# A change to a kernel

A Trainium2 kernel in Tile for eight cores. Each change is traced through the code before it is run; then its result is given, and at the end why.

## The inputs

From the reference program:

~~~python
kernel_name = 'mk_adaln_d1_jaxref_r8_93625d'
~~~

The reference program's inputs, by name, type and shape, before any split over the cores:

~~~text
L0_attn_x: bfloat16 [4, 512, 512]
L0_attn_wq_a: bfloat16 [128, 512]
L0_attn_q_a_ln_w: bfloat16 [128]
L0_attn_wq_b: bfloat16 [4096, 128]
L0_attn_wkv_a: bfloat16 [96, 512]
L0_attn_kv_a_ln_w: bfloat16 [32]
L0_attn_wkv_b: bfloat16 [6144, 32]
L0_attn_wo: bfloat16 [512, 4096]
L0_ffn_w_gate: bfloat16 [1376, 512]
L0_ffn_w_up: bfloat16 [1376, 512]
L0_ffn_w_down: bfloat16 [512, 1376]
L0_c: bfloat16 [4, 512]
L0_wmod: bfloat16 [512, 3072]
~~~

## The kernel

This version passes the check below.

~~~python
import contextlib
import math
import ml_dtypes
import numpy as np
import concourse.bass as bass
import concourse.tile as tile
from concourse import mybir
BF = mybir.dt.bfloat16
F32 = mybir.dt.float32
F16 = mybir.dt.float16
ALU = mybir.AluOpType
AF = mybir.ActivationFunctionType
AX = mybir.AxisListType
P = 128
NCORES = 8
GROUPS = [list(range(8))]
BATCH = ("core_a", "core_b")
ALL = ("core_a", "core_b", "hbm")
SCALE = 128 ** -0.5 * (0.1 * math.log(128.0) + 1.0) ** 2
NEG = -1e30
NI = 1376
IC = 172
def input_shard_spec():
    return {
        "L0_attn_x": (BATCH, None, None),
        "L0_c": (BATCH, None),
        "L0_attn_wq_b": (ALL, None),
        "L0_attn_wkv_b": (ALL, None),
        "L0_attn_wo": (None, ALL),
        "L0_ffn_w_gate": (ALL, None),
        "L0_ffn_w_up": (ALL, None),
        "L0_ffn_w_down": (ALL, None),
    }
def _slots(p):
    return [3 - p, p, 1 - p, 2 - 2 * p]
def _tables():
    dim, base, factor = 64, 10000.0, 128.0
    def corr(r):
        return dim * math.log(1024 / (r * 2 * math.pi)) / (2 * math.log(base))
    low = max(math.floor(corr(32.0)), 0)
    high = min(math.ceil(corr(1.0)), dim - 1)
    hi = high + 0.001 if low == high else float(high)
    ramp = np.clip((np.arange(dim // 2, dtype=np.float32) - low) / (hi - low), 0.0, 1.0)
    keep = 1.0 - ramp
    extra = 1.0 / base ** (np.arange(0, dim, 2, dtype=np.float32) / dim)
    inv = extra / factor * (1.0 - keep) + extra * keep
    f = np.outer(np.arange(512, dtype=np.float32), inv)
    cos, sin = np.cos(f).astype(np.float32), np.sin(f).astype(np.float32)
    tk = np.zeros((2, P, 4, 2, 32), np.float32)
    tq = np.zeros((2, P, 2, 2, 256), np.float32)
    for p in range(2):
        for s, t in enumerate(_slots(p)):
            tk[p, :, s, 0] = cos[t * P:(t + 1) * P]
            tk[p, :, s, 1] = sin[t * P:(t + 1) * P]
            if s < 2:
                c = np.repeat(cos[t * P:(t + 1) * P].T, 4, axis=0)
                d = np.repeat(sin[t * P:(t + 1) * P].T, 4, axis=0)
                for j in range(2):
                    tq[p, :, 0, j, s * P:(s + 1) * P] = c
                    tq[p, :, 1, j, s * P:(s + 1) * P] = d
    cst = np.zeros((P, 448), np.float32)
    cst[:, 0:128] = np.eye(P)
    q, k = np.arange(P)[:, None], np.arange(P)[None, :]
    cst[:, 128:256] = np.where(k <= q, 0.0, NEG)
    cst[:, 320:448] = np.where(k <= q, 0.0, NEG).T
    for i in range(32):
        cst[64 + 2 * i, 256 + i] = 1.0
        cst[64 + 2 * i + 1, 256 + 32 + i] = 1.0
    bf = ml_dtypes.bfloat16
    return (tk.reshape(2 * P, 256), tq.astype(np.float16).reshape(2 * P, 1024), cst.astype(bf),
            np.eye(P, dtype=np.float16))
def kernel(tc: tile.TileContext, ins: dict, outs: list) -> None:
    nc = tc.nc
    out = outs[0]
    x, c, wmod = ins["L0_attn_x"], ins["L0_c"], ins["L0_wmod"]
    wqa, wkva = ins["L0_attn_wq_a"], ins["L0_attn_wkv_a"]
    wqb, wkvb, wo = ins["L0_attn_wq_b"], ins["L0_attn_wkv_b"], ins["L0_attn_wo"]
    wg, wu, wd = ins["L0_ffn_w_gate"], ins["L0_ffn_w_up"], ins["L0_ffn_w_down"]
    tk_np, tq_np, cst_np, idh_np = _tables()
    tk_d = nc.inline_tensor(tk_np, name="tabk")
    tq_d = nc.inline_tensor(tq_np, name="tabq")
    cst_d = nc.inline_tensor(cst_np, name="tabc")
    idh_d = nc.inline_tensor(idh_np, name="tabi")
    par = nc.partition_id() % 2
    with contextlib.ExitStack() as ctx:
        wp = ctx.enter_context(tc.sbuf_pool(name="w", bufs=1))
        work = ctx.enter_context(tc.sbuf_pool(name="work", bufs=3))
        pmm = ctx.enter_context(tc.psum_pool(name="pmm", bufs=3))
        pst = ctx.enter_context(tc.psum_pool(name="pst", bufs=3))
        pac = ctx.enter_context(tc.psum_pool(name="pac", bufs=2))
        def mm(shape, dt=F32):
            return pmm.tile(shape, dt, tag="mm", name="mm")
        def st(shape, dt=F32):
            return pst.tile(shape, dt, tag="st", name="st")
        def ac(shape, dt=F32):
            return pac.tile(shape, dt, tag="acc", name="acc")
        def W(shape, dt, name):
            return wp.tile(shape, dt, name=name)
        xs = W([P, 4, 512], BF, "xs")
        cst = W([P, 448], BF, "cst")
        idh = W([P, P], F16, "idh")
        wqkv = W([P, 2, 512], BF, "wqkv")
        cT = W([P, 4], BF, "cT")
        wmt = {}
        wmp = ctx.enter_context(tc.sbuf_pool(name="wmp", bufs=4))
        one = ctx.enter_context(tc.sbuf_pool(name="one", bufs=1))
        def load_wm(i, eng):
            wmt[i] = wmp.tile([P, 4, 512], BF, tag="wm", name="wm")
            eng.dma_start(out=wmt[i][:], in_=wmv[:, :, 512 * i:512 * i + 512])
        wmv = wmod[:, :].rearrange("(k p) n -> p k n", p=P)
        wq_sb = W([P, 4, 128], BF, "wq_sb")
        wk_sb = W([64, 4, 32], BF, "wk_sb")
        wv_sb = W([P, 4, 32], BF, "wv_sb")
        kvb = wkvb[:, :].rearrange("(h d) r -> d h r", d=192)
        tk = W([P, 4, 64], F32, "tk")
        tq = W([P, 2, 512], F16, "tq")
        qlwB = W([P, P], BF, "qlwB")
        kvw = W([P, 32], BF, "kvw")
        wo_sb = W([P, 4, 512], BF, "wo_sb")
        wgu = W([86, 2, 2, 512], BF, "wgu")
        wd_sb = W([64, NI], BF, "wd_sb")
        offs = [(3 - par), par, (1 - par), (2 - par * 2)]
        load_wm(1, nc.sync)
        nc.scalar.dma_start(out=cT[:], in_=c[0, :].rearrange("(k p) -> p k", p=P))
        nc.scalar.dma_start(out=cst[:], in_=cst_d[:, :])
        for s in range(4):
            nc.sync.dma_start(out=xs[:, s, :], in_=x[0, bass.ds(offs[s] * P, P), :])
        load_wm(0, nc.sync)
        nc.scalar.dma_start(out=wqkv[:, 0, :], in_=wqa[:, :])
        nc.scalar.dma_start(out=wqkv[0:96, 1, :], in_=wkva[:, :])
        nc.scalar.dma_start(out=wq_sb[:], in_=wqb[:, :].rearrange("(h d) q -> d h q", d=P))
        nc.scalar.dma_start(out=wk_sb[:], in_=kvb[0:64])
        nc.gpsimd.dma_start(out=idh[:], in_=idh_d[:, :])
        nc.gpsimd.dma_start(out=qlwB[:], in_=ins["L0_attn_q_a_ln_w"][:].rearrange("(o r) -> o r", o=1).broadcast_to([P, P]))
        nc.gpsimd.dma_start(out=kvw[:], in_=ins["L0_attn_kv_a_ln_w"][:].rearrange("(o r) -> o r", o=1).broadcast_to([P, 32]))
        nc.sync.dma_start(out=tq[:].rearrange("p a b -> p (a b)"), in_=tq_d[bass.ds(par * P, P), :])
        nc.sync.dma_start(out=tk[:].rearrange("p a b -> p (a b)"), in_=tk_d[bass.ds(par * P, P), :])
        warm = W([P, 1], F32, "warm")
        nc.vector.memset(warm[:], 0.0)
        nc.scalar.activation(warm[:], warm[:], AF.Exp)
        ident = cst[:, 0:128]
        maskn = cst[:, 128:256]
        maskT = cst[:, 320:448]
        ones32 = W([P, P], F32, "ones32")
        nc.gpsimd.memset(ones32[:], 1.0)
        eps5 = W([P, 1], F32, "eps5")
        nc.vector.memset(eps5[:], 1e-5)
        ones16 = W([P, P], F16, "ones16")
        nc.gpsimd.memset(ones16[:], 1.0)
        nmx = [W([P, P], F16, f"nmx{i}") for i in range(2)]
        for t in nmx:
            nc.gpsimd.memset(t[:], 0.0)
        early = tc.manual_schedule(engines={mybir.EngineType.Pool})
        early.__enter__()
        e = W([P, 4], F32, "silu_e")
        nc.scalar.activation(e[:], cT[:], AF.Exp, scale=-1.0)
        nc.vector.tensor_scalar(e[:], e[:], 1.0, None, ALU.add)
        nc.vector.reciprocal(e[:], e[:])
        nc.vector.tensor_tensor(e[:], cT[:], e[:], ALU.mult)
        scH = W([P, 2, 4], BF, "scH")
        nc.vector.tensor_copy(scH[:, 0], e[:])
        nc.vector.tensor_tensor(scH[:, 1], e[:], scH[:, 0], ALU.subtract)
        def modcol(i):
            ps = mm([P, 4])
            for m in range(4):
                for k in range(8):
                    nc.tensor.matmul(ps[:, m:m + 1], wmt[i][:, k % 4, P * m:P * (m + 1)], scH[:, k // 4, k % 4:k % 4 + 1],
                                     start=(k == 0), stop=(k == 7))
            return ps
        wT = W([P, 4, 224], BF, "wT")
        ps = mm([P, 4, 96], BF)
        for k in range(4):
            nc.tensor.transpose(ps[:, k, :], wqkv[0:96, 1, P * k:P * (k + 1)], ident[0:96, 0:96])
        nc.scalar.copy(wT[:, :, 0:96], ps[:])
        ps = mm([P, 4, 128], BF)
        for k in range(4):
            nc.tensor.transpose(ps[:, k, :], wqkv[:, 0, P * k:P * (k + 1)], ident)
        nc.scalar.copy(wT[:, :, 96:224], ps[:])
        mv = W([P, 4, 2], F32, "mv")
        xT = W([P, 4, 512], BF, "xT")
        for s in range(4):
            bs = work.tile([P, 6], F32, tag="bs", name="bs")
            nc.vector.bn_stats(bs[:], xs[:, s, :])
            nc.vector.bn_aggr(mv[:, s, :], bs[:])
            ps = mm([P, 4, P], BF)
            for k in range(4):
                nc.tensor.transpose(ps[:, k, :], xs[:, s, P * k:P * (k + 1)], ident)
            nc.scalar.copy(xT[:, :, P * s:P * (s + 1)], ps[:])
        wcat = W([P, 3, 32, 4], F16, "wcat")
        ps = mm([P, 4, 32])
        ps2 = mm([P, 2, 4, 32])
        for h in range(4):
            nc.tensor.matmul(ps[:, h, :], wq_sb[0:64, h, :], wk_sb[:, h, :], start=True, stop=True)
        for h in range(4):
            nc.tensor.matmul(ps2[:, :, h, :], wq_sb[64:128, h, :], cst[64:128, 256:320], start=True, stop=True)
        nc.scalar.copy(wcat[:, 0].rearrange("p r h -> p h r"), ps[:])
        nc.vector.tensor_copy(wcat[:, 1:3].rearrange("p j r h -> p j h r"), ps2[:])
        wq_all = W([P, 8, 384], F16, "wq_all")
        with tc.collective(replica_groups=GROUPS, shared_outs=[wq_all[:]], sems=1) as cc:
            inc = cc.remote_dma_broadcast_einops(wq_all[:], wcat[:].rearrange("p j r h -> p (j r h)"), remote_sem=cc.sems[0], repeat="R p f -> S p R f")
            cc.wait_inc(cc.sems[0], inc, acquire=[wq_all[:]])
        nc.gpsimd.dma_start(out=wgu[:, 0], in_=wg[:, :].rearrange("(a p) n -> p a n", p=86))
        nc.gpsimd.dma_start(out=wgu[:, 1], in_=wu[:, :].rearrange("(a p) n -> p a n", p=86))
        nc.gpsimd.dma_start(out=wd_sb[:], in_=wd[:, :])
        nc.gpsimd.dma_start(out=wv_sb[:], in_=kvb[64:192])
        nc.gpsimd.dma_start(out=wo_sb[:], in_=wo[:, :].rearrange("(b p) n -> p b n", p=P))
        for i in (2, 5, 3, 4):
            load_wm(i, nc.gpsimd)
        ca = W([P, 4], F32, "ca")
        sca = W([P, 4, 2], F16, "sca")
        ps = modcol(1)
        nc.vector.tensor_scalar(ca[:], ps[:], 1.0, None, ALU.add)
        wS = W([P, 4, 224], F16, "wS")
        for k in range(4):
            nc.vector.tensor_scalar(wS[:, k, :], wT[:, k, :], ca[:, k:k + 1], None, ALU.mult)
        nc.vector.tensor_scalar(sca[:, :, 0], ca[:], -1.0, None, ALU.mult)
        v5 = W([P, 4], F32, "v5")
        nc.vector.tensor_scalar(v5[:], mv[:, :, 1], 1e-5, None, ALU.add)
        ep = W([P, 4], F32, "ep")
        nc.vector.tensor_scalar(ep[:], v5[:], 1e-6, None, ALU.mult)
        stt = W([P, 4, 2], F16, "stt")
        nc.vector.tensor_copy(stt[:, :, 0], mv[:, :, 0])
        r1 = W([P, 4], F32, "r1")
        sd = W([P, 4], F32, "sd")
        nc.scalar.activation(sd[:], mv[:, :, 1], AF.Sqrt, bias=eps5[:])
        nc.vector.reciprocal(r1[:], sd[:])
        nc.vector.tensor_copy(stt[:, :, 1], sd[:])
        nc.vector.tensor_tensor(tk[:], tk[:], r1[:].unsqueeze(2).to_broadcast([P, 4, 64]), ALU.mult)
        augT = W([2, 4, P], F16, "augT")
        ps = mm([2, 4, P], F16)
        for s in range(4):
            nc.tensor.transpose(ps[:, s, :], stt[:, s, :], idh[:])
        nc.vector.tensor_copy(augT[:], ps[:])
        psq = st([P, 2, P])
        psk = st([P, 4, 96])
        parts = [(psq[:, s, :], s, 96, 224) for s in range(2)] + [(psk[:, s, :], s, 0, 96) for s in range(4)]
        for dst, s, lo, hi in parts:
            for k in range(4):
                nc.tensor.matmul(dst, xT[:, k, P * s:P * (s + 1)], wS[:, k, lo:hi], start=(k == 0 and s == 0), stop=False, skip_group_check=True)
        ps = modcol(0)
        nc.vector.tensor_copy(sca[:, :, 1], ps[:])
        augW = W([2, 224], F16, "augW")
        ps = mm([2, 224])
        for k in range(4):
            nc.tensor.matmul(ps[:], sca[:, k, :], wT[:, k, :], start=(k == 0), stop=(k == 3))
        nc.vector.tensor_copy(augW[:], ps[:])
        for dst, s, lo, hi in parts:
            nc.tensor.matmul(dst, augT[:, s, :], augW[:, lo:hi], start=False, stop=True, skip_group_check=True)
        rr = W([P, 6], F32, "rr")
        junk = W([P, 3, P], F32, "junk")
        ss = W([P, 6], F32, "ss")
        jk4 = junk[:, 2].rearrange("p (s r) -> p s r", r=32)
        for s in range(2):
            nc.scalar.activation(junk[:, s], psq[:, s, :], AF.Square, accum_out=ss[:, s:s + 1])
        nc.scalar.activation(jk4, psk[:, :, 0:32], AF.Square)
        nc.vector.tensor_reduce(ss[:, 2:6], jk4, AX.X, ALU.add)
        nc.vector.scalar_tensor_tensor(rr[:, 0:2], ss[:, 0:2], 1.0 / 128, ep[:, 0:2], ALU.mult, ALU.add)
        nc.vector.scalar_tensor_tensor(rr[:, 2:6], ss[:, 2:6], 1.0 / 32, ep[:], ALU.mult, ALU.add)
        rs6 = W([P, 6], F32, "rs6")
        nc.scalar.activation(rs6[:], rr[:], AF.Sqrt)
        nc.vector.reciprocal(rr[:], rs6[:])
        nc.scalar.activation(warm[:], rs6[:, 0:1], AF.Exp, scale=-1.0)
        qn = W([P, 2, P], F16, "qn")
        qlT = W([P, 256], F16, "qlT")
        ps = mm([P, 2, P], F16)
        for s in range(2):
            nc.vector.scalar_tensor_tensor(qn[:, s, :], psq[:, s, :], rr[:, s:s + 1], qlwB[:], ALU.mult, ALU.mult)
            nc.tensor.transpose(ps[:, s, :], qn[:, s, :], idh[:])
        nc.vector.tensor_copy(qlT[:], ps[:].rearrange("p a b -> p (a b)"))
        Q = wp.tile([P, 32, 256], F16, tag="Qo", name="Q")
        def qproj(g):
            p1 = mm([P, 2, 256])
            for j in range(2):
                nc.tensor.matmul(p1[:, j, :], wq_all[:, g, P * (j + 1):P * (j + 2)], qlT[:], start=True, stop=True)
            ab = work.tile([P, 3, 256], F16, tag="ab", name="ab")
            nc.scalar.copy(ab[:, 0:2], p1[:])
            p2 = mm([P, 256])
            nc.tensor.matmul(p2[:], wq_all[:, g, 0:P], qlT[:], start=True, stop=True)
            nc.scalar.copy(ab[:, 2], p2[:])
            nc.sync.dma_start(out=Q[0:32, 4 * g:4 * g + 4, :], in_=ab[:, 2, :])
            u = work.tile([P, 2, 256], F16, tag="u", name="u")
            v = work.tile([P, 2, 256], F16, tag="v", name="v")
            nc.vector.tensor_tensor(u[:].rearrange("p a b -> p (a b)"), ab[:, 0:2].rearrange("p a b -> p (a b)"), tq[:, 0, :], ALU.mult)
            nc.vector.tensor_tensor(v[:].rearrange("p a b -> p (a b)"), ab[:, 0:2].rearrange("p a b -> p (a b)"), tq[:, 1, :], ALU.mult)
            rp = work.tile([P, 2, 256], F16, tag="rp", name="rp")
            nc.vector.tensor_tensor(rp[:, 0], u[:, 0], v[:, 1], ALU.subtract)
            nc.sync.dma_start(out=Q[32:64, 4 * g:4 * g + 4, :], in_=rp[:, 0, :])
            nc.vector.tensor_tensor(rp[:, 1], u[:, 1], v[:, 0], ALU.add)
            nc.sync.dma_start(out=Q[64:96, 4 * g:4 * g + 4, :], in_=rp[:, 1, :])
        qproj(0)
        kvaug = W([P, 4, 33], F16, "kvaug")
        kcat = W([P, 4, 97], F16, "kcat")
        nc.gpsimd.memset(kvaug[:, :, 32:33], 1.0)
        nc.gpsimd.memset(kcat[:, :, 96:97], 1.0)
        tkv = tk[:].rearrange("p s (a f) -> p s a f", a=2)
        kpe = psk[:, :, 32:96].rearrange("p s (f t) -> p s f t", t=2)
        ra = W([P, 4, 4, 32], F32, "ra")
        nc.vector.tensor_tensor(ra[:, 0], kpe[:, :, :, 0], tkv[:, :, 0, :], ALU.mult)
        nc.vector.tensor_tensor(ra[:, 1], kpe[:, :, :, 1], tkv[:, :, 1, :], ALU.mult)
        nc.vector.tensor_tensor(ra[:, 2], kpe[:, :, :, 1], tkv[:, :, 0, :], ALU.mult)
        nc.vector.tensor_tensor(ra[:, 3], kpe[:, :, :, 0], tkv[:, :, 1, :], ALU.mult)
        nc.vector.tensor_tensor(kcat[:, :, 32:64], ra[:, 0], ra[:, 1], ALU.subtract)
        nc.vector.tensor_tensor(kcat[:, :, 64:96], ra[:, 2], ra[:, 3], ALU.add)
        for s in range(4):
            nc.vector.scalar_tensor_tensor(kvaug[:, s, 0:32], psk[:, s, 0:32], rr[:, 2 + s:3 + s], kvw[:], ALU.mult, ALU.mult)
        nc.vector.tensor_copy(kcat[:, :, 0:32], kvaug[:, :, 0:32])
        KT = W([97, 4, P], F16, "KT")
        ps = mm([97, 4, P], F16)
        for s in range(4):
            nc.tensor.transpose(ps[:, s, :], kcat[:, s, :], idh[:])
        nc.scalar.copy(KT[:], ps[:])
        early.__exit__(None, None, None)
        O = W([P, 2, 32, 32], F16, "O")
        OT = W([P, 8, 256], F16, "OT")
        held = {}
        def s_items(g):
            nm = nmx[g % 2]
            nv = nm[:, 0:8].rearrange("p (h t) -> p h t", t=2)
            def one_head(h):
                ps = mm([P, 384])
                H = 4 * g + h
                nc.tensor.matmul(ps[:], Q[0:96, H, 0:P], KT[0:96, 0:3, :].rearrange("p a b -> p (a b)"), start=True, stop=False, skip_group_check=True)
                nc.tensor.matmul(ps[:, 0:P], ident, maskn, start=False, stop=True, skip_group_check=True)
                nc.vector.tensor_reduce(nv[:, h, 0:1], ps[:], AX.X, ALU.max, negate=True)
            def second():
                ps = mm([P, 4, P])
                for h in range(4):
                    nc.tensor.matmul(ps[:, h, :], Q[0:96, 4 * g + h, P:256], KT[0:96, 1, :], start=(h == 0), stop=False, skip_group_check=True)
                nc.tensor.matmul(ps[:], ident, maskn.unsqueeze(1).to_broadcast([P, 4, P]), start=False, stop=True, skip_group_check=True)
                nc.vector.tensor_reduce(nv[:, :, 1], ps[:], AX.X, ALU.max, negate=True)
            def last():
                ps = mm([P, 4, P])
                for h in range(4):
                    nc.tensor.matmul(ps[:, h, :], Q[0:96, 4 * g + h, bass.ds(par * P, P)], KT[0:96, 3, :], start=True, stop=True, skip_group_check=True)
                mw = work.tile([P, 4, 1], F16, tag="mw", name="mw")
                nc.vector.tensor_reduce(mw[:, :, 0], ps[:], AX.X, ALU.max, negate=True)
                nc.vector.tensor_tensor(nv[:, :, bass.ds(par, 1)], nv[:, :, bass.ds(par, 1)], mw[:], ALU.min)
            return [lambda h=h: one_head(h) for h in range(4)] + [second, last]
        def nm_row(g):
            pt = ac([P, P], F16)
            nc.tensor.transpose(pt[:], nmx[g % 2][:], idh[:])
            nT = work.tile([8, P], F16, tag="nT", name="nT")
            nc.scalar.copy(nT[:], pt[0:8, :])
            nc.sync.dma_start(out=Q[96:97, 4 * g:4 * g + 4, :], in_=nT[:])
        def e_items(g):
            G = slice(4 * g, 4 * g + 4)
            e0 = work.tile([P, 4, P], F16, tag="e0", name="e0")
            e1 = work.tile([P, 4, 2, P], F16, tag="e1", name="e1")
            e2 = work.tile([P, 4, P], F16, tag="e2", name="e2")
            e3 = work.tile([P, 4, P], F16, tag="e3", name="e3")
            held[g] = (e0, e1, e2, e3)
            def diag():
                p = st([P, 512])
                nc.tensor.matmul(p[:], KT[:, 0, :], Q[0:97, G, 0:P], start=True, stop=False)
                nc.tensor.matmul(p[:], ident, maskT.unsqueeze(1).to_broadcast([P, 4, P]), start=False, stop=True)
                nc.scalar.activation(e0[:].rearrange("p a b -> p (a b)"), p[:], AF.Exp, scale=SCALE)
            def full():
                p = st([P, 512])
                nc.tensor.matmul(p[:], KT[:, 2, :], Q[0:97, G, 0:P], start=True, stop=True)
                nc.scalar.activation(e2[:].rearrange("p a b -> p (a b)"), p[:], AF.Exp, scale=SCALE)
            def both(j):
                p = st([P, 512])
                nc.tensor.matmul(p[:], KT[:, 1, :], Q[0:97, 4 * g + 2 * j:4 * g + 2 * j + 2, :], start=True, stop=False)
                nc.tensor.matmul(p[:].rearrange("p (h t q) -> p h t q", h=2, t=2)[:, :, 1, :], ident, maskT.unsqueeze(1).to_broadcast([P, 2, P]), start=False, stop=True)
                nc.scalar.activation(e1[:, 2 * j:2 * j + 2].rearrange("p a b c -> p (a b c)"), p[:], AF.Exp, scale=SCALE)
            def last():
                p = st([P, 512])
                nc.tensor.matmul(p[:], KT[:, 3, :], Q[0:97, G, bass.ds(par * P, P)], start=True, stop=True)
                nc.scalar.activation(e3[:].rearrange("p a b -> p (a b)"), p[:], AF.Exp, scale=SCALE)
            return [diag, full, lambda: both(0), lambda: both(1), last]
        def avp(g):
            e0, e1, e2, e3 = held.pop(g)
            acc = ac([P, 4, 2, 33])
            for h in range(4):
                nc.tensor.matmul(acc[:, h, bass.ds(par, 1), :], e3[:, h, :], kvaug[:, 3, :], start=True, stop=False, skip_group_check=True)
                nc.tensor.matmul(acc[:, h, 0, :], e0[:, h, :], kvaug[:, 0, :], start=False, stop=False, skip_group_check=True)
                nc.tensor.matmul(acc[:, h, 0, :], e1[:, h, 0, :], kvaug[:, 1, :], start=False, stop=False, skip_group_check=True)
                nc.tensor.matmul(acc[:, h, 0, :], e2[:, h, :], kvaug[:, 2, :], start=False, stop=False, skip_group_check=True)
                nc.tensor.matmul(acc[:, h, 1, :], e1[:, h, 1, :], kvaug[:, 1, :], start=False, stop=True, skip_group_check=True)
            av = acc[:].rearrange("p h t r -> p t h r")
            rec = work.tile([P, 2, 4, 1], F32, tag="rec", name="rec")
            nc.vector.reciprocal(rec[:], av[:, :, :, 32:33])
            nc.vector.tensor_tensor(O[:, :, 4 * g:4 * g + 4, :], av[:, :, :, 0:32], rec[:].to_broadcast([P, 2, 4, 32]), ALU.mult)
        def o_t(g):
            pt = ac([P, 2, P], F16)
            for t in range(2):
                nc.tensor.transpose(pt[:, t, :], O[:, t, 4 * g:4 * g + 4, :].rearrange("p a b -> p (a b)"), idh[:])
            nc.scalar.copy(OT[:, g, :], pt[:].rearrange("p a b -> p (a b)"))
        asum = W([P, 4], F32, "asum")
        aall = W([P, 8, 4], F32, "aall")
        scl = W([P, 4], F32, "scl")
        thr = W([P, 2, 4], F32, "thr")
        s3 = W([P, 1], F32, "s3")
        wvo_all = W([P, 8, 512], F16, "wvo_all")
        tgu = W([P, 2, 4, IC], BF, "tgu")
        td = W([P, 11, 64], BF, "td")
        gu_all = W([P, 2, 4, 8, IC], BF, "gu_all")
        d_all = W([P, 8, 704], BF, "d_all")
        def prep_sums():
            nc.gpsimd.memset(asum[:], 0.0)
            jk = one.tile([86, NI], BF, tag="g1", name="jk")
            nc.scalar.activation(jk[:, 0:1024], wgu[:, 0].rearrange("p a n -> p (a n)"), AF.Abs, accum_out=asum[0:86, 0:1])
            nc.scalar.activation(jk[:, 0:1024], wgu[:, 1].rearrange("p a n -> p (a n)"), AF.Abs, accum_out=asum[0:86, 1:2])
            nc.scalar.activation(jk[0:64, :], wd_sb[:], AF.Abs, accum_out=asum[0:64, 2:3])
            with tc.collective(replica_groups=GROUPS, shared_outs=[aall[:]], sems=1, stream="a") as cc:
                inc = cc.remote_dma_broadcast_einops(aall[:], asum[:], remote_sem=cc.sems[0], repeat="R p f -> S p R f")
                cc.wait_inc(cc.sems[0], inc, acquire=[aall[:]])
        def prep_thr():
            ps = ac([P, 8, 4])
            nc.tensor.matmul(ps[:].rearrange("p a b -> p (a b)"), ones32[:], aall[:].rearrange("p a b -> p (a b)"), start=True, stop=True)
            nc.vector.tensor_reduce(scl[:], ps[:].rearrange("p a b -> p b a"), AX.X, ALU.add)
            nc.vector.tensor_scalar(scl[:], scl[:], 1.0 / (NI * 512), None, ALU.mult)
            nc.vector.tensor_scalar(thr[:, 0], scl[:], 1e-5, 0.5, ALU.add, ALU.mult)
            nc.vector.tensor_scalar(thr[:, 1], thr[:, 0], -1.0, None, ALU.mult)
            nc.vector.tensor_tensor(s3[:], scl[:, 0:1], scl[:, 1:2], ALU.mult)
            nc.vector.tensor_tensor(s3[:], s3[:], scl[:, 2:3], ALU.mult)
            nc.vector.tensor_scalar(s3[:], s3[:], -1.0, None, ALU.mult)
        qts = {}
        def prep_quant(i):
            n, f = (86, 1024) if i < 2 else (64, NI)
            src = wgu[:, i].rearrange("p a n -> p (a n)") if i < 2 else wd_sb[:]
            qt = W([86, NI], BF, f"qt{i}")
            g1 = one.tile([86, NI], BF, tag="g1", name="g1")
            eng = nc.gpsimd if i < 2 else nc.vector
            eng.tensor_scalar(g1[0:n, 0:f], src, thr[0:n, 0, i:i + 1], None, ALU.is_gt)
            eng.tensor_scalar(qt[0:n, 0:f], src, thr[0:n, 1, i:i + 1], None, ALU.is_lt)
            eng.tensor_tensor(qt[0:n, 0:f], qt[0:n, 0:f], g1[0:n, 0:f], ALU.subtract)
            qts[i] = qt
        def prep_qT(i):
            qt = qts[i]
            if i < 2:
                ps = ac([P, 4, IC], BF)
                for k in range(4):
                    for a in range(2):
                        nc.tensor.transpose(ps[:, k, 86 * a:86 * a + 86], qt[:, 512 * a + P * k:512 * a + P * (k + 1)], ident[0:86, 0:86])
                nc.scalar.copy(tgu[:, i], ps[:])
            else:
                ps = ac([P, 11, 64], BF)
                for k in range(11):
                    m = min(P, NI - P * k)
                    nc.tensor.transpose(ps[0:m, k, :], qt[0:64, P * k:P * k + m], ident[0:64, 0:64])
                nc.gpsimd.memset(td[:, 10, :], 0.0)
                nc.scalar.copy(td[:, 0:10, :], ps[:, 0:10, :])
                nc.scalar.copy(td[0:96, 10, :], ps[0:96, 10, :])
        def prep_gather():
            for i in range(2):
                with tc.collective(replica_groups=GROUPS, shared_outs=[gu_all[:, i]], sems=1, stream=f"g{i}") as cc:
                    inc = cc.remote_dma_broadcast_einops(gu_all[:, i], tgu[:, i], remote_sem=cc.sems[0], repeat="R p b i -> S p b R i")
                    cc.wait_inc(cc.sems[0], inc, acquire=[gu_all[:, i]])
            with tc.collective(replica_groups=GROUPS, shared_outs=[d_all[:]], sems=1, stream="d") as cc:
                inc = cc.remote_dma_broadcast_einops(d_all[:], td[:].rearrange("p a b -> p (a b)"), remote_sem=cc.sems[0], repeat="R p f -> S p R f")
                cc.wait_inc(cc.sems[0], inc, acquire=[d_all[:]])
        wvo = W([P, 512], F16, "wvo")
        def prep_wvo():
            woT = W([P, 4, 512], BF, "woT")
            for h in range(4):
                ps = ac([P, 4, P], BF)
                for b in range(4):
                    nc.tensor.transpose(ps[:, b, :], wo_sb[:, b, P * h:P * (h + 1)], ident)
                nc.scalar.copy(woT[:, h, :], ps[:].rearrange("p a b -> p (a b)"))
            ps = ac([P, 512])
            for h in range(4):
                nc.tensor.matmul(ps[32 * h:32 * h + 32, :], wv_sb[:, h, :], woT[:, h, :], start=True, stop=True)
            nc.scalar.copy(wvo[:], ps[:])
        def prep_wvo_gather():
            with tc.collective(replica_groups=GROUPS, shared_outs=[wvo_all[:]], sems=1, stream="v") as cc:
                inc = cc.remote_dma_broadcast_einops(wvo_all[:], wvo[:], remote_sem=cc.sems[0], repeat="R p f -> S p R f")
                cc.wait_inc(cc.sems[0], inc, acquire=[wvo_all[:]])
        ga16 = W([P, 512], F16, "ga16")
        gbs = W([P, 512], F32, "gbs")
        sb_ = W([P, 4], F32, "sb")
        cb = W([P, 4], F32, "cb")
        def gate(i, dst):
            ps = modcol(i)
            ab = work.tile([P, 4], F32, tag="gab", name="gab")
            m = work.tile([P, 4], F32, tag="gm", name="gm")
            nc.vector.tensor_scalar(m[:], ps[:], 0.0, 2.0, ALU.is_ge, ALU.mult)
            nc.vector.scalar_tensor_tensor(ab[:], m[:], -1.0, ps[:], ALU.add, ALU.mult)
            nc.vector.tensor_scalar(ab[:], ab[:], 0.25, None, ALU.max)
            nc.vector.scalar_tensor_tensor(ab[:], m[:], -1.0, ab[:], ALU.add, ALU.mult)
            ps = ac([P, 512])
            for k in range(4):
                dg = work.tile([P, P], F16, tag="dg", name="dg")
                nc.vector.tensor_scalar(dg[:], idh[:], ab[:, k:k + 1], None, ALU.mult)
                nc.tensor.matmul(ps[:, P * k:P * (k + 1)], ones16[:], dg[:], start=(k == 0), stop=(k == 3), skip_group_check=True)
            nc.scalar.copy(dst[:], ps[:])
        def prep_sc():
            nc.vector.tensor_copy(sb_[:], modcol(3)[:])
            nc.vector.tensor_scalar(cb[:], modcol(4)[:], 1.0, None, ALU.add)
        def fold_ga():
            for g in range(8):
                nc.gpsimd.tensor_tensor(wvo_all[:, g, :], wvo_all[:, g, :], ga16[:], ALU.mult)
        def scale_gb():
            nc.gpsimd.tensor_scalar(gbs[:], gbs[:], s3[:], None, ALU.mult)
        x1 = W([P, 2, 512], F32, "x1")
        pwo = []
        def wo_part(lo, hi):
            if not pwo:
                pwo.extend([mm([P, 512]), mm([P, 512])])
            for t in range(2):
                for g in range(lo, hi):
                    nc.tensor.matmul(pwo[t][:], OT[:, g, t * P:t * P + P], wvo_all[:, g, :], start=(g == 0), stop=(g == 7))
        fill = {0: [prep_sums], 1: [prep_thr, lambda: prep_quant(0), lambda: prep_quant(1), prep_wvo],
                2: [prep_wvo_gather, lambda: gate(2, ga16)], 3: [lambda: gate(5, gbs), fold_ga, prep_sc],
                4: [lambda: prep_quant(2)],
                5: [lambda: prep_qT(0), lambda: prep_qT(1)], 6: [lambda: prep_qT(2), prep_gather, scale_gb],
                8: [lambda: wo_part(0, 5)], 9: [lambda: wo_part(5, 7)], 10: [lambda: wo_part(7, 8)]}
        with tc.manual_schedule(engines={mybir.EngineType.PE, mybir.EngineType.Pool}):
            qproj(1)
            for g in range(11):
                S = s_items(g) if g < 8 else []
                E = e_items(g - 2) if 0 <= g - 2 < 8 else []
                order = S[0:2]
                if 0 <= g - 1 < 8:
                    order.append(lambda: nm_row(g - 1))
                order += E[0:1]
                if 0 <= g - 3 < 8:
                    order.append(lambda: avp(g - 3))
                order += S[2:3] + E[1:2] + S[3:4] + E[2:3]
                if g + 2 < 8:
                    order.append(lambda: qproj(g + 2))
                order += S[4:5] + E[3:4]
                if 0 <= g - 3 < 8:
                    order.append(lambda: o_t(g - 3))
                order += S[5:6] + E[4:5]
                order += fill.get(g, [])
                for f in order:
                    f()
        h2T = W([P, 4, 256], F16, "h2T")
        nc.scalar.activation(warm[:], OT[:, 7, 0:1], AF.Square)
        nc.scalar.activation(warm[:], warm[:], AF.Sqrt)
        for t in range(2):
            nc.vector.tensor_tensor(x1[:, t, :], pwo[t][:], xs[:, t, :], ALU.add)
            bs = work.tile([P, 6], F32, tag="bs", name="bs")
            m2 = work.tile([P, 2], F32, tag="m2", name="m2")
            nc.vector.bn_stats(bs[:], x1[:, t, :])
            nc.vector.bn_aggr(m2[:], bs[:])
            rs = work.tile([P, 1], F32, tag="rs", name="rs")
            nc.scalar.activation(rs[:], m2[:, 1:2], AF.Sqrt, bias=eps5[:])
            nc.vector.reciprocal(rs[:], rs[:])
            xn2 = work.tile([P, 512], F16, tag="xn2", name="xn2")
            nc.vector.tensor_scalar(xn2[:], x1[:, t, :], m2[:, 0:1], rs[:], ALU.subtract, ALU.mult)
            ps = mm([P, 4, P], F16)
            for k in range(4):
                nc.tensor.transpose(ps[:, k, :], xn2[:, P * k:P * (k + 1)], idh[:])
            for k in range(4):
                if k % 2:
                    nc.scalar.activation(h2T[:, k, t * P:t * P + P], ps[:, k, :], AF.Identity, bias=sb_[:, k:k + 1], scale=cb[:, k:k + 1])
                else:
                    nc.vector.tensor_scalar(h2T[:, k, t * P:t * P + P], ps[:, k, :], cb[:, k:k + 1], sb_[:, k:k + 1], ALU.mult, ALU.add)
        inter = W([P, 2, 12, P], BF, "inter")
        guf = [gu_all[:, i].rearrange("p b r i -> p b (r i)") for i in range(2)]
        dv = d_all[:].rearrange("p r (k o) -> p k r o", o=64)
        ob = W([P, 2, 512], BF, "ob")
        oall = wp.tile([P, 2, 8, 512], BF, tag="Qo", name="oall")
        def gateup(t):
            T = slice(t * P, t * P + P)
            for i in range(6):
                ps = st([P, 2, 2, P])
                n = P if i < 5 else 96
                cs = 2 if i < 5 else 1
                for a in range(cs):
                    c0 = P * (2 * i + a)
                    for j in range(2):
                        for k in range(4):
                            nc.tensor.matmul(ps[0:n, j, a, :], guf[j][:, k, c0:c0 + n], h2T[:, k, T], start=(k == 0), stop=(k == 3))
                gs = work.tile([P, 2, P], BF, tag="gs", name="gs")
                nc.scalar.copy(gs[0:n, 0:cs], ps[0:n, 0, 0:cs])
                nc.vector.tensor_tensor(inter[0:n, t, 2 * i:2 * i + cs, :], ps[0:n, 1, 0:cs], gs[0:n, 0:cs], ALU.mult)
        def down(t):
            ps = mm([P, 8, 64])
            for i in range(11):
                n = min(P, NI - P * i)
                nc.tensor.matmul(ps[:], inter[0:n, t, i, :], dv[0:n, i], start=(i == 0), stop=(i == 10))
            tmp = work.tile([P, 512], F32, tag="tmp", name="tmp")
            nc.vector.tensor_tensor(tmp[:], ps[:].rearrange("p a b -> p (a b)"), gbs[:], ALU.mult)
            nc.vector.tensor_tensor(ob[:, t, :], tmp[:], x1[:, t, :], ALU.add)
        def send(t):
            with tc.collective(replica_groups=GROUPS, shared_outs=[oall[:, t]], sems=1, stream=f"o{t}") as cc:
                inc = cc.remote_dma_broadcast_einops(oall[:, t], ob[:, t], remote_sem=cc.sems[0], repeat="R p f -> S p R f")
                cc.wait_inc(cc.sems[0], inc, acquire=[oall[:, t]])
            ov = oall[:, t].rearrange("p (b q) d -> p b q d", q=2)
            for q in range(2):
                T = _slots(q)[t]
                eng = nc.sync if q == 0 else nc.scalar
                eng.dma_start(out=out[:, T * P:(T + 1) * P, :].rearrange("b p d -> p b d"), in_=ov[:, :, q, :])
        gateup(0)
        down(0)
        send(0)
        gateup(1)
        down(1)
        send(1)
~~~

## The check

Each version is built for the chip and then run in the instruction-level simulator with its race detector on. The run must end, and the outputs must be finite and agree with the reference within bounds. A version can fail by a data race, a semaphore race, a deadlock, NaN or inf, wrong values, a read of memory that it has not written, or a refusal by the build. The simulator fills memory that was never written with NaN and refuses most reads of bytes that still belong to an earlier tile. Tile gives a tile its slot at its first write; tiles of one tag take their slots in the order in which the code first writes them, while other ready work may be reordered; a deadlock over slots is found when the kernel is built.

## Change 1, to the kernel above

~~~diff
--- before.py
+++ after.py
@@ -160,8 +160,8 @@
         scH = W([P, 2, 4], BF, "scH")
         nc.vector.tensor_copy(scH[:, 0], e[:])
         nc.vector.tensor_tensor(scH[:, 1], e[:], scH[:, 0], ALU.subtract)
-        def modcol(i):
-            ps = mm([P, 4])
+        def modcol(i, alloc=mm):
+            ps = alloc([P, 4])
             for m in range(4):
                 for k in range(8):
                     nc.tensor.matmul(ps[:, m:m + 1], wmt[i][:, k % 4, P * m:P * (m + 1)], scH[:, k // 4, k % 4:k % 4 + 1],
@@ -269,12 +269,12 @@
         nc.vector.tensor_copy(qlT[:], ps[:].rearrange("p a b -> p (a b)"))
         Q = wp.tile([P, 32, 256], F16, tag="Qo", name="Q")
         def qproj(g):
-            p1 = mm([P, 2, 256])
+            p1 = st([P, 2, 256])
             for j in range(2):
                 nc.tensor.matmul(p1[:, j, :], wq_all[:, g, P * (j + 1):P * (j + 2)], qlT[:], start=True, stop=True)
             ab = work.tile([P, 3, 256], F16, tag="ab", name="ab")
             nc.scalar.copy(ab[:, 0:2], p1[:])
-            p2 = mm([P, 256])
+            p2 = st([P, 256])
             nc.tensor.matmul(p2[:], wq_all[:, g, 0:P], qlT[:], start=True, stop=True)
             nc.scalar.copy(ab[:, 2], p2[:])
             nc.sync.dma_start(out=Q[0:32, 4 * g:4 * g + 4, :], in_=ab[:, 2, :])
@@ -451,13 +451,13 @@
                 inc = cc.remote_dma_broadcast_einops(d_all[:], td[:].rearrange("p a b -> p (a b)"), remote_sem=cc.sems[0], repeat="R p f -> S p R f")
                 cc.wait_inc(cc.sems[0], inc, acquire=[d_all[:]])
         wvo = W([P, 512], F16, "wvo")
+        woT = W([P, 4, 512], BF, "woT")
+        def prep_woT(h):
+            ps = ac([P, 4, P], BF)
+            for b in range(4):
+                nc.tensor.transpose(ps[:, b, :], wo_sb[:, b, P * h:P * (h + 1)], ident)
+            nc.scalar.copy(woT[:, h, :], ps[:].rearrange("p a b -> p (a b)"))
         def prep_wvo():
-            woT = W([P, 4, 512], BF, "woT")
-            for h in range(4):
-                ps = ac([P, 4, P], BF)
-                for b in range(4):
-                    nc.tensor.transpose(ps[:, b, :], wo_sb[:, b, P * h:P * (h + 1)], ident)
-                nc.scalar.copy(woT[:, h, :], ps[:].rearrange("p a b -> p (a b)"))
             ps = ac([P, 512])
             for h in range(4):
                 nc.tensor.matmul(ps[32 * h:32 * h + 32, :], wv_sb[:, h, :], woT[:, h, :], start=True, stop=True)
@@ -470,23 +470,26 @@
         gbs = W([P, 512], F32, "gbs")
         sb_ = W([P, 4], F32, "sb")
         cb = W([P, 4], F32, "cb")
-        def gate(i, dst):
-            ps = modcol(i)
+        dgs = {}
+        def gate_a(i):
+            ps = modcol(i, ac)
             ab = work.tile([P, 4], F32, tag="gab", name="gab")
             m = work.tile([P, 4], F32, tag="gm", name="gm")
             nc.vector.tensor_scalar(m[:], ps[:], 0.0, 2.0, ALU.is_ge, ALU.mult)
             nc.vector.scalar_tensor_tensor(ab[:], m[:], -1.0, ps[:], ALU.add, ALU.mult)
             nc.vector.tensor_scalar(ab[:], ab[:], 0.25, None, ALU.max)
             nc.vector.scalar_tensor_tensor(ab[:], m[:], -1.0, ab[:], ALU.add, ALU.mult)
+            dg = work.tile([P, 4, P], F16, tag="dg", name="dg")
+            for k in range(4):
+                nc.vector.tensor_scalar(dg[:, k, :], idh[:], ab[:, k:k + 1], None, ALU.mult)
+            dgs[i] = dg
+        def gate_b(i, dst):
             ps = ac([P, 512])
-            for k in range(4):
-                dg = work.tile([P, P], F16, tag="dg", name="dg")
-                nc.vector.tensor_scalar(dg[:], idh[:], ab[:, k:k + 1], None, ALU.mult)
-                nc.tensor.matmul(ps[:, P * k:P * (k + 1)], ones16[:], dg[:], start=(k == 0), stop=(k == 3), skip_group_check=True)
+            nc.tensor.matmul(ps[:], ones16[:], dgs[i][:].rearrange("p a b -> p (a b)"), start=True, stop=True)
             nc.scalar.copy(dst[:], ps[:])
         def prep_sc():
-            nc.vector.tensor_copy(sb_[:], modcol(3)[:])
-            nc.vector.tensor_scalar(cb[:], modcol(4)[:], 1.0, None, ALU.add)
+            nc.vector.tensor_copy(sb_[:], modcol(3, ac)[:])
+            nc.vector.tensor_scalar(cb[:], modcol(4, ac)[:], 1.0, None, ALU.add)
         def fold_ga():
             for g in range(8):
                 nc.gpsimd.tensor_tensor(wvo_all[:, g, :], wvo_all[:, g, :], ga16[:], ALU.mult)
@@ -500,32 +503,38 @@
             for t in range(2):
                 for g in range(lo, hi):
                     nc.tensor.matmul(pwo[t][:], OT[:, g, t * P:t * P + P], wvo_all[:, g, :], start=(g == 0), stop=(g == 7))
-        fill = {0: [prep_sums], 1: [prep_thr, lambda: prep_quant(0), lambda: prep_quant(1), prep_wvo],
-                2: [prep_wvo_gather, lambda: gate(2, ga16)], 3: [lambda: gate(5, gbs), fold_ga, prep_sc],
-                4: [lambda: prep_quant(2)],
-                5: [lambda: prep_qT(0), lambda: prep_qT(1)], 6: [lambda: prep_qT(2), prep_gather, scale_gb],
-                8: [lambda: wo_part(0, 5)], 9: [lambda: wo_part(5, 7)], 10: [lambda: wo_part(7, 8)]}
+        def L(f, *a):
+            return lambda: f(*a)
+        fill = {0: [prep_sums, L(prep_woT, 0), L(prep_woT, 1)],
+                1: [prep_thr, L(prep_quant, 0), L(prep_quant, 1), L(prep_woT, 2), L(prep_woT, 3)],
+                2: [prep_wvo, prep_wvo_gather, L(gate_a, 2)],
+                3: [L(gate_b, 2, ga16), L(gate_a, 5)],
+                4: [L(gate_b, 5, gbs), fold_ga, L(prep_quant, 2)],
+                5: [prep_sc, L(prep_qT, 0)], 6: [L(prep_qT, 1), L(prep_qT, 2)], 7: [prep_gather, scale_gb]}
         with tc.manual_schedule(engines={mybir.EngineType.PE, mybir.EngineType.Pool}):
             qproj(1)
-            for g in range(11):
-                S = s_items(g) if g < 8 else []
-                E = e_items(g - 2) if 0 <= g - 2 < 8 else []
-                order = S[0:2]
-                if 0 <= g - 1 < 8:
-                    order.append(lambda: nm_row(g - 1))
-                order += E[0:1]
-                if 0 <= g - 3 < 8:
-                    order.append(lambda: avp(g - 3))
-                order += S[2:3] + E[1:2] + S[3:4] + E[2:3]
+            for g in range(8):
+                S = s_items(g)
+                E = e_items(g - 2) if g >= 2 else [L(int)] * 5
+                F = fill.get(g, [])
+                order = [S[0], E[0], S[1]]
+                if g >= 3:
+                    order.append(L(avp, g - 3))
+                order += [E[1], S[2]]
+                if g >= 4:
+                    order.append(L(o_t, g - 4))
+                order += [E[2], S[3]]
+                if g >= 1:
+                    order.append(L(nm_row, g - 1))
                 if g + 2 < 8:
-                    order.append(lambda: qproj(g + 2))
-                order += S[4:5] + E[3:4]
-                if 0 <= g - 3 < 8:
-                    order.append(lambda: o_t(g - 3))
-                order += S[5:6] + E[4:5]
-                order += fill.get(g, [])
+                    order.append(L(qproj, g + 2))
+                order += [S[4], E[3]] + F[0::2] + [S[5], E[4]] + F[1::2]
                 for f in order:
                     f()
+            E = e_items(6)
+            for f in [E[0], L(avp, 5), E[1], L(nm_row, 7), L(o_t, 4), E[2], E[3], E[4], L(wo_part, 0, 5), L(avp, 6), L(o_t, 5)] + e_items(7) + [
+                      L(o_t, 6), L(wo_part, 5, 7), L(avp, 7), L(o_t, 7), L(wo_part, 7, 8)]:
+                f()
         h2T = W([P, 4, 256], F16, "h2T")
         nc.scalar.activation(warm[:], OT[:, 7, 0:1], AF.Square)
         nc.scalar.activation(warm[:], warm[:], AF.Sqrt)
~~~

### Trace

1. The hunks in order.
 - `modcol` gains `alloc=mm`.
 - `qproj` takes `p1` and `p2` from `st` (tag "st", 3 banks) instead of `mm`.
 - `woT` moves out of `prep_wvo`; `prep_woT(h)` fills one head through `ac`.
 - `gate` splits into `gate_a` (`modcol(i, ac)`, mask arithmetic, a `[P, 4, P]` `dg` kept in `dgs`) and `gate_b` (one matmul of N=512).
 - `prep_sc` uses `ac`.
 - `fill` is redistributed, the loop is reordered to 8 trips, and a tail list follows it.

2. `modcol(i, ac)`: the tile is `[P, 4]` F32 in one bank. Each column's eight matmuls close before the next column opens, so a `first_mm` clear of the bank harms no open sum: the finished columns keep their data, as the Trainium skill's PSUM page states that only bits are cleared. Calls 1 and 0 keep `mm`.

3. `qproj` in "st". Can the first calls starve behind `psq` and `psk`? First writes run `psq`, `psk`, `p1(0)`, `p2(0)`, `p1(1)`. `p1(0)` takes the third bank. `p2(0)` needs one of the three banks released, and `psq`'s serves: its last readers are the `qn` lines, printed before `qproj(0)` and independent of it. `p1(1)` can take `psk`'s bank, last read by the `kvaug` loop, which does not need `qproj(1)`. No cycle. `p1` is 2×256×4 = 2048 bytes, exactly one bank.

4. Steady state of "st", trip g=4: E tiles of group 2 and `p1`, `p2` of group 6. Each has one ACT copy or Exp as its reader, and that reader needs no later PE instruction except through work slots. `ab` has 3 slots, freed by its DMA and the `tensor_tensor` reads. Closed.

5. `woT`: who writes each head before `prep_wvo`? `F[0::2]` and `F[1::2]` reorder fill. Trip 0: even gives `prep_sums`, `prep_woT(1)`; odd gives `prep_woT(0)`. Trip 1: even gives `prep_thr`, `prep_quant(1)`, `prep_woT(3)`; odd gives `prep_quant(0)`, `prep_woT(2)`. Trip 2 even starts with `prep_wvo`. All four heads are written by then.

6. Does the swap of quant 1 before quant 0 matter? `qts` is keyed by i, `thr` is computed by `prep_thr` first, and tag "g1" with one slot is first written as `jk`, then g1 of 1, then of 0, then of 2, each freed by its subtract or Abs. Readers `prep_qT(0)`, `(1)`, `(2)` come at trips 5, 6, 6. Closed.

7. The gates. Trip 2 even: `gate_a(2)`; odd: `prep_wvo_gather`, after `prep_wvo`. Trip 3: `gate_b(2, ga16)`, then `gate_a(5)`. Trip 4 even: `gate_b(5, gbs)`, `prep_quant(2)`; odd: `fold_ga`, which finds `ga16` and a gathered `wvo_all`. Trip 5: `prep_sc`, `prep_qT(0)`. Trip 7: `prep_gather` (tgu and td complete after trip 6), then `scale_gb`, which has `s3` and `gbs`. `dg` is filled for all k before it is published. The single matmul has a 128×512 fp16 moving operand and one bank of output: legal. Column k·128+q receives ab[q, k], as the four old matmuls gave.

8. Is there a Pool cycle? Pool runs sums, quant 1, quant 0, wvo gather, fold, td memset, gather, scale. Each waits on PE work from the same or an earlier trip. PE's `prep_thr` waits for `aall`, which Pool gathered in trip 0. `fold_ga` waits on `gate_b(2)`. Nothing waits backwards.

9. "acc", two banks: `avp`, `o_t`, `nm_row`, woT, gates and transposes each hold one tile whose readers follow directly; all first writes are PE writes in program order. `prep_sc` copies modcol 3 before needing modcol 4's result. No hold and wait.

10. Softmax order. `nm_row(g-1)` reads `nmx[(g-1)%2]` in trip g, after S(g-1) ended; S(g+1) rewrites it one trip later. E(g-2) in trip g needs Q row 96 from `nm_row(g-2)`, issued in trip g-1. Tail: E(6) uses `nm_row(6)` of trip 7; `nm_row(7)` stands ahead of `e_items(7)`. `qproj(g+2)` still precedes S(g+2).

11. `held`: trip 3 runs `avp(0)` after E(1)[0], and E(0) was issued in trip 2. Tail: `avp(5)` uses E(5) of trip 7. `e_items(7)` is called while the list is built, which only creates tiles; slots come at first write. Tag e0 with three slots: group 7 takes group 4's, freed by `avp(4)` in trip 7. The `L(int)` placeholders emit nothing.

12. OT: the loop gives `o_t` 0 to 3; the tail runs `o_t(4)` before `wo_part(0, 5)`, 5 and 6 before `wo_part(5, 7)`, and 7 before the last part. Each `avp` precedes its `o_t`. `pwo` holds two "mm" banks; no tail item allocates mm, and the third bank serves the later transpose until `x1` frees the others.

13. Space: `dg` grows 256 to 1024 bytes, times 3 = +2304. Total in bytes per partition: pool w's larger tiles 148304; wmp 16384; one 2752; the larger work tiles 14592 × 3 = 43776. Sum 211216. Small tiles rounded to 32 bytes: 22 in w = 704, seven work tags × 32 × 3 = 672, rounding of `kvaug` and `kcat` 48. Total 212640. The Trainium skill's SBUF page gives about 208 KiB usable. It fits by about 200 bytes. `woT` was already counted under its name, so its move adds nothing. This margin is thin, and any further small reserve is unprinted.

14. Weighing: no unordered access, missing writer or slot cycle was found. The riskiest new access is `p2` of `qproj(0)` taking `psq`'s bank, closed by the `qn` reads that precede it. The leftover risk is a build refusal over the space margin. The forecast is a pass.

Verdict before the run: it passes the check (chance of passing: 84 in 100).

### Result

The version passed the check.

## Why change 1 passed

A near version read memory that it had not written, or went out of bounds:

~~~text
concourse.bass_interp.WorkerFailure: Worker process crashed during simulation: 1 (exit code 1), 2 (exit code 1), 3 (exit code 1), 4 (exit code 1), 5 (exit code 1), 6 (exit code 1), 7 (exit code 1), 8 (exit code 1)
Worker 1 raised RuntimeError: Attempt to read data for sbuf tensor td_469 (id: 78) accessed memory that's uninitialized
(The other workers' errors are in this exception's `raised`, and on stderr.)
~~~

From that version to this one:

~~~diff
--- before.py
+++ after.py
@@ -511,5 +511,5 @@
                 3: [L(gate_b, 2, ga16), L(gate_a, 5)],
                 4: [L(gate_b, 5, gbs), fold_ga, L(prep_quant, 2)],
-                5: [prep_sc, L(prep_qT, 0)], 6: [L(prep_qT, 1), L(prep_qT, 2), prep_gather, scale_gb]}
+                5: [prep_sc, L(prep_qT, 0)], 6: [L(prep_qT, 1), L(prep_qT, 2)], 7: [prep_gather, scale_gb]}
         with tc.manual_schedule(engines={mybir.EngineType.PE, mybir.EngineType.Pool}):
             qproj(1)
~~~

The likeliest place to break is the new split of each trip's fill list: `F[0::2]` goes before `S[5], E[4]` and `F[1::2]` after, so list order is no longer issue order.

In the near version trip 6 held `[L(prep_qT, 1), L(prep_qT, 2), prep_gather, scale_gb]`. The even half is `prep_qT(1)`, `prep_gather`; the odd half is `prep_qT(2)`, `scale_gb`. `prep_gather` thus sends `td` to all cores before `prep_qT(2)`, its only writer (the `memset` and two copies), has been issued. A read written earlier in the program has no earlier write to depend on, so nothing delays it. The message names `td_469` as uninitialized.

This version keeps trip 6 to the two transposes and puts `7: [prep_gather, scale_gb]`. Now `prep_qT(1)` fills `tgu[:, 1]` and `prep_qT(2)` fills `td` one trip before the sends.

The kernel before change 1 had `prep_qT(2)`, `prep_gather` and `scale_gb` in one list, with `prep_qT(1)` a trip earlier, but `order += fill.get(g, [])` ran them as listed.

The deciding rule, that program order of writer and reader sets the dependency, comes from the code and Tile's tracking; the message confirms it.

On a chip. No chip run of this version is shown, and a pass in the simulator leaves that open.

The trace in hindsight. The forecast was right. Step 7 decided it, with "tgu and td complete after trip 6"; step 6 had placed `prep_qT(1)` and `prep_qT(2)` in trip 6, and step 5 had seen that the two halves reorder the list, though it wrote them out only for trips 0 to 2. The final step named `p2` of `qproj(0)` as the riskiest access, whereas the near run broke at the fill split. One false phrase: step 12, "no tail item allocates mm"; `wo_part(0, 5)` in the tail makes two `mm` calls for `pwo`, and no other tail item does, so its conclusion stands. Step 8's "Each waits on PE work" is also too wide: the sums and the `td` memset wait on no PE work, but its finding of no cycle stands. The space sum recounts to 212640 of about 212,800 bytes. The pass settles the doubt about a build refusal over that margin, and it agrees with step 3 that the "st" slots do not deadlock; it does not show which slot each tile took.

To carry over. When a list of work items is dealt out by `[0::2]` and `[1::2]`, write out each trip's real order and check that each buffer's writer still precedes its reader, above all where both sit in one trip.
